# A change to a kernel

A Trainium2 kernel in raw Bass. Each change is traced through the code before it is run; then its result is given, and at the end why.

## The inputs

The reference program's inputs, by name, type and shape:

~~~text
x: float32 [3125, 128]
src: int32 [103125]
dst: int32 [103125]
edge_attr_64: float32 [103125, 64]
L0_gnn_W1: float32 [128, 128]
L0_gnn_b1: float32 [128]
L0_gnn_W2: float32 [128, 128]
L0_gnn_b2: float32 [128]
L1_gnn_W_in: float32 [128, 128]
L1_gnn_b_in: float32 [128]
L1_gnn_W_out: float32 [128, 128]
L1_gnn_b_out: float32 [128]
L1_gnn_w_ih: float32 [384, 256]
L1_gnn_w_hh: float32 [384, 128]
L1_gnn_b_ih: float32 [384]
L1_gnn_b_hh: float32 [384]
L2_gnn_u: float32 [64, 64]
L2_gnn_w1: float32 [256, 256]
L2_gnn_b1: float32 [256]
L2_gnn_w2: float32 [256, 256]
L2_gnn_b2: float32 [256]
L2_gnn_w3: float32 [256, 128]
L2_gnn_b3: float32 [128]
L3_gnn_Ws0: float32 [128, 256]
L3_gnn_Wn0: float32 [128, 256]
L3_gnn_b0: float32 [256]
L3_gnn_Ws1: float32 [256, 128]
L3_gnn_Wn1: float32 [256, 128]
L3_gnn_b1: float32 [128]
~~~

## The kernel

This version passes the check below. Parts that the changes do not touch are left out, as marked.

~~~python
from contextlib import ExitStack
import concourse.bass as bass
from concourse import mybir
F32 = mybir.dt.float32
F32R = mybir.dt.float32r
BF16 = mybir.dt.bfloat16
FP16 = mybir.dt.float16
U8 = mybir.dt.uint8
I32 = mybir.dt.int32
ALU = mybir.AluOpType
ACT = mybir.ActivationFunctionType
AX = mybir.AxisListType
N = 3125
E = 103125
D = 128
DE = 64
LO, HI = 125, 25
# ... lines 18 to 37 left out
CH = 392
NC = 8
NP = CH * NC
# ... lines 41 to 50 left out
def gnn_program(nc, x, src, dst, edge_attr, p, out):
    with ExitStack() as ctx:
        def sb(name, shape, dt):
            return ctx.enter_context(nc.sbuf_tensor(name, shape, dt))
        def sem(name):
            return ctx.enter_context(nc.semaphore(name))
        counts = sb("counts", [LO, HI, NP], U8)
        xT = sb("xT", [D, NP], F32)
        eaT = sb("eaT", [D, NP], F32)
        rowb = sb("rowb", [D, NP], F32)
        wa = sb("wa", [D, HI * D], F32)
        wb = sb("wb", [D, HI * D], F32)
        f_hi_all = sb("f_hi", [D, HI, D], F32R)
        f_lo_all = sb("f_lo", [D, HI, D], F32R)
        stage_all = sb("stage", [D, 2 * NP], F32R)
        f_hi, f_lo, stage = f_hi_all[:LO, :, :], f_lo_all[:LO, :, :], stage_all[:LO, :]
        ident = sb("ident", [128, 128], F32)
# ... lines 68 to 74 stand in the diff
        tmp = sb("tmp", [D, 4, CH], F32)
        dis_col = sb("dis_col", [LO, HI], F32)
        in_inv = sb("in_inv", [LO, HI], F32)
        small = sb("small", [D, 16], F32)
        ones_bf = small[:, 11:12].bitcast(BF16)[:, 0:1]
        g_rows_r = sb("g_rows_r", [LO, 2 * D], F32R)[:, :]
        dis_tmp = tmp[:LO, 3, 0:HI]
        dis_rest = tmp[:LO, 3, 32:32 + HI]
        dis_part = tmp[:LO, 3, 64:64 + 3 * HI].bitcast(BF16)[:, 0:3 * HI].rearrange("p (k h) -> p k h", k=3)
        tmp_row = tmp[:LO, :, :].rearrange("p a b -> p (a b)")
        unlike_junk = tmp_row[:, 0:500].bitcast(U8)
        unlike = tmp_row[:, 600:640]
        corner = tmp_row[:, 640:640 + LO]
        bank = [ctx.enter_context(nc.psum_tensor(f"bank{i}", [128, 512], F32)) for i in range(8)]
# ... lines 89 to 92 left out
        before = free[:, 0:GP * NS * 2].bitcast(BF16).rearrange("p (g b) -> p g b", g=GP)
# ... lines 94 to 101 left out
        lists_i = wa[:LO, 0:NQ * 2 * SLOTS].bitcast(I32)
# ... lines 103 to 112 left out
        xT_bf = xT[:, :].bitcast(BF16)
        rowb_bf = rowb[:, :].bitcast(BF16)
        tmp_f = tmp[:, :, :].rearrange("p a b -> p (a b)")
# ... lines 116 to 123 left out
        def carve(n):
            at[0] += n
            return xT[:, at[0] - n:at[0]]
# ... lines 127 to 135 left out
        w_order = [f"wih{i}" for i in range(6)] + [f"whh{i}" for i in range(3)]
        wt = {n: wl1[:, (i + 3) * D:(i + 4) * D] for i, n in enumerate(w_order)}
        gate_w = wl1[:, 3 * D:9 * D]
        gate_pairs = gate_w.rearrange("p (g k n) -> p g k n", g=3, k=2)
        wt["L0_gnn_W1"], wt["L0_gnn_W2"] = wl3[:, 0:D], wl3[:, D:2 * D]
# ... lines 141 to 149 left out
        BIAS_AT, PARTS = 96, 3
        bias_rows = slice(BIAS_AT, BIAS_AT + 2 * PARTS)
        bias_f = wb[bias_rows, 17 * D:20 * D]
        bias_part = wb[bias_rows, 14 * D:17 * D].bitcast(BF16)[:, 0:3 * D]
        bias_bf = wl1[bias_rows, 0:3 * D].bitcast(BF16)[:, 0:3 * D]
        has_edges = eaT[bias_rows, :].bitcast(BF16)[:, 0:NP]
        edge_rows = eaT[bias_rows, :].bitcast(BF16)[:, NP:2 * NP]
        raw = wb[:, 0:11 * D].rearrange("p (w n) -> p w n", w=11)
# ... lines 158 to 163 stand in the diff
        g_rows = tmp[:LO, 0, 0:2 * D]
        g_idx = small[:LO, 12:13].bitcast(I32)
        g_key_i = small[:LO, 13:14].bitcast(I32)
        g_key = small[:LO, 14:15]
        g_bad = small[:, 6:7]
        g_most = small[:, 8:9]
# ... lines 170 to 173 left out
        s = {n: sem(n) for n in (
            "edges_in x_in w_in const_made last_made starts_made idx_made pool_w dve_w act_w "
            "slots_clean list_made list_t list_kept lo_hot key_hot dst_hot unit_made unit_kept ea_made ea_kept deg_in deg_out "
            "dis_split raw_in raw_t raw_kept xt_made xt_kept f_hi_made f_lo_made nodes_made set_d_ready set_d_used set_a_ready "
            "set_a_used sum_kept fm_done fm_kept fm_more pre_made gate_h norm_t norm_var norm_sd norm_scale norm_za norm_zd "
# ... lines 179 to 185 stand in the diff
        g_rounded = {k: sem(f"g_rounded{k}") for k in (1, 2, 3, 5, 6, 7)}
        g_rows_in = {k: sem(f"g_rows_in{k}") for k in (0, 1, 2, 3, 5, 6, 7)}
        out_done = [sem(f"out_done{b}") for b in range(3)]
        list_in = [sem(f"list_in{q}") for q in range(NQ)]
# ... lines 190 to 193 left out
        class Count:
            def __init__(self):
                self.n = 0
            def next(self):
                self.n += 1
                return self.n
# ... lines 200 to 205 left out
        def chunk(c):
            return slice(c * CH, (c + 1) * CH) if isinstance(c, int) else bass.ds(c * CH, CH)
# ... lines 208 to 314 left out
        def flag_of(eng):
            eng.wait_ge(s["flag_made"], 2)
# ... lines 317 to 398 left out
        def _(sp):
            def degrees_to_tiles(landed):
                for r in range(2):
                    sp.dma_start(dis_col[:, r:HI - 1:2], deg_d[0:PAIRED].rearrange("(h l r) -> r l h", l=LO, r=2)[r]).then_inc(landed, 16)
                sp.dma_start(dis_col[:, HI - 1:HI], deg_d[PAIRED:N].rearrange("(l a) -> l a", a=1)).then_inc(landed, 16)
# ... lines 404 to 407 left out
            for e in range(NE):
# ... lines 409 to 416 left out
                if e >= X_FROM and (e - X_FROM) % X_EVERY == 0 and (e - X_FROM) // X_EVERY <= PAIRS:
                    h = (e - X_FROM) // X_EVERY * 2
                    a, n = h * LO, min(2, HI - h)
                    sp.dma_start(wa[:LO, h * D:(h + n) * D], x[a:a + n * LO, :].rearrange("(p r) f -> p (r f)", r=n)).then_inc(s["x_in"], 16)
# ... lines 421 to 424 left out
            for r in range(2):
                sp.dma_start(dis_col[:, r:HI - 1:2], deg_d[0:PAIRED].rearrange("(h l r) -> r l h", l=LO, r=2)[r]).then_inc(s["deg_in"], 16)
# ... lines 427 to 435 left out
            sp.dma_start(dis_col[:, HI - 1:HI], deg_d[PAIRED:N].rearrange("(l a) -> l a", a=1)).then_inc(s["deg_in"], 16)
# ... lines 437 to 443 left out
            sp.wait_ge(s["fold_kept"], 2)
# ... lines 445 to 450 left out
            sp.wait_ge(s["gates_done"], 4 * NC - 2)
# ... lines 452 to 468 left out
        def _(pool):
# ... lines 470 to 479 left out
            nc.gpsimd.memset(cols[:, C_EPS:C_EPS + 1], EPS).then_inc(s["const_made"], 1)
# ... lines 481 to 498 left out
            pool.wait_ge(s["flag_part"], 1)
# ... lines 500 to 520 left out
        def _(act):
            def col_load(c, ap, n):
                act.dma_start(cols[0:ap.shape[0] // n, c:c + n], ap.rearrange("(k p) -> p k", k=n)).then_inc(s["w_in"], 16)
# ... lines 524 to 536 left out
            act.dma_start(cols[0:DE, C_U:C_U + 1], p["L2_gnn_u"][0:1, :].rearrange("a f -> f a")).then_inc(s["w_in"], 16)
            col_load(C_BIN, p["L1_gnn_b_in"], 1)
            col_load(C_BOUT, p["L1_gnn_b_out"], 1)
            act.dma_start(wt["L0_gnn_W1"], p["L0_gnn_W1"]).then_inc(s["w_in"], 16)
            act.dma_start(wt["L0_gnn_W2"], p["L0_gnn_W2"]).then_inc(s["w_in"], 16)
            act.wait_ge(s["const_made"], 7)
            nc.scalar.activation(small[:, 10:11], mean_w[:, :], ACT.Copy).then_inc(s["act_w"], 1)
            def keep_lists(q):
                for k, kept in enumerate((lo_list, key_list)):
                    act.wait_ge(s["list_t"], 2 * q + 2)
                    nc.scalar.activation(kept[:, q * QL:(q + 1) * QL, :],
                                         bank[7][:, :].bitcast(BF16)[:, k * 256:(k + 1) * 256].rearrange("p (j c) -> p c j", j=2)[:, 0:QL, :],
                                         ACT.Copy).then_inc(s["list_kept"], 1)
# ... lines 550 to 559 left out
            for g in range(NGP):
                for u, (ug, i, n) in enumerate(UNITS):
# ... lines 562 to 565 left out
                    nc.scalar.activation(counts[:, :, d0:d0 + n * BW],
                                         bank[u % UB][:LO, 0:n * BK].rearrange("p (d h) -> p h d", h=HI), ACT.Copy).then_inc(s["unit_kept"], 1)
# ... lines 568 to 571 left out
                nc.scalar.activation(eaT[0:DE + 1, 2 * g * EW:(2 * g + ne) * EW], bank[5 + g % 2][0:DE + 1, 0:ne * EW], ACT.Copy).then_inc(s["ea_kept"], 1)
# ... lines 573 to 575 left out
            for i, (g, n) in enumerate(GROUPS):
                act.wait_ge(s["xt_made"], i + 1)
                nc.scalar.activation(at_nodes(xT[:, g * LO:(g + n) * LO], n), by_node(bank[4 + i % 4][:, 0:n * LO], n), ACT.Copy).then_inc(s["xt_kept"], 1)
# ... lines 579 to 581 left out
            for g in range(3):
                n = 4 if g < 2 else 1
                act.wait_ge(s["raw_t"], g + 1)
                nc.scalar.activation(wl1[:, (3 + 4 * g) * D:(3 + 4 * g + n) * D], bank[g][:, 0:n * D], ACT.Copy).then_inc(s["raw_kept"], 1)
            xn = wa[:LO, :].rearrange("p (h f) -> p h f", h=HI)
            for i, (g, n) in enumerate(GROUPS):
                act.wait_ge(s["nodes_made"], i + 1)
                nc.scalar.activation(f_hi[:, g:g + n, :], xn[:, g:g + n, :], ACT.Copy).then_inc(s["f_hi_made"], 1)
            def keep_row(i):
                for k, (g, n) in enumerate(GROUPS):
                    act.wait_ge(s["row_made"], NGR * i + k + 1)
                    nc.scalar.activation(at_nodes(rowb[:, g * LO:(g + n) * LO], n), by_node(bank[4 + k % 4][:, 0:n * LO], n), ACT.Copy).then_inc(s["row_kept"], 1)
            act.wait_ge(s["fold_made"], 3)
# ... lines 595 to 600 stand in the diff
                m = h * 2 + u // 2
                act.wait_ge(s["set_a_used"], pair * 4 + (16 * q + m + 1))
                nc.scalar.activation(set_buffer(u, m), counts[:, SETS[u][0]:sum(SETS[u]), chunk(c)], ACT.Copy).then_inc(s["set_a_ready"], 1)
            def rest_of_sum(q, done=()):
# ... lines 605 to 609 left out
            def upper_halves(i):
                for k, (g, n) in enumerate(GROUPS):
                    act.wait_ge(s["nodes_made"], (1, 2)[i == 4] * NGR + k + 1)
                    nc.scalar.activation(f_hi[:, g:g + n, :], bank[4 + k % 4][:LO, 0:n * D].rearrange("p (h f) -> p h f", h=n),
                                         ACT.Copy).then_inc(s["f_hi_made"], 1)
            def deviations(i, part):
                n = n_place(i, part)
                act.wait_ge(s["norm_var"], parts_until(i, part))
                nc.scalar.activation(n["sd"], n["var"], ACT.Sqrt, bias=cols[:LO, C_EPS:C_EPS + 1], scale=1.0 / D).then_inc(s["norm_sd"], 1)
            def scaled(i, k):
# ... lines 620 to 625 left out
                for h in range(n):
                    last = nc.scalar.activation(z_group(i, k)[:, h, :], bank[NORM_BANK[i][k]][:LO, h * D:(h + 1) * D], ACT.Identity,
                                                scale=p["scale"][:, o + h:o + h + 1], bias=p["shift"][:, o + h:o + h + 1])
                last.then_inc(s["norm_za"], 1)
            def keep_back(i, k):
                g, n = GROUPS[k]
                act.wait_ge(s["norm_back"], NGR * i + k + 1)
                nc.scalar.activation(at_nodes(xT[:, g * LO:(g + n) * LO], n), by_node(bank[BACK_BANK[i][k]][:, 0:n * LO], n), ACT.Copy).then_inc(s["xt_a"], 1)
            def high_part(i, k):
                g, n = GROUPS[k]
                wait_scaled(act, i, k)
                nc.scalar.activation(f_hi[:, g:g + n, :], z_group(i, k), ACT.Copy).then_inc(s["f_hi_made"], 1)
            act.wait_ge(s["w_in"], 14 * 16)
            rest_of_sum(0)
            for c in range(NC):
                act.wait_ge(s["fm_done"], c + 1)
                nc.scalar.activation(wa[:, chunk(c)], bank[c % 2][:, 0:CH], ACT.Relu, bias=cols[:, C_B1:C_B1 + 1]).then_inc(s["fm_kept"], 1)
# ... lines 643 to 654 left out
            with act.If(taken):
                act.wait_ge(s["g_redo"], R_TILES + 4)
                nc.scalar.activation(n_whole("sd")[:, 0:20], n_whole("var")[:, 0:20], ACT.Sqrt, bias=cols[:LO, C_EPS:C_EPS + 1], scale=1.0 / D).then_inc(s["g_redo"], 1)
# ... lines 658 to 678 left out
            for c in range(NC):
                act.wait_ge(s["gates_done"], 4 * c + 1)
                if c >= 1:
                    act.wait_ge(s["gate_y"], c)
                nc.scalar.activation(tmp[:, 0, :], bank[0][:, 0:CH], ACT.Sigmoid, bias=cols[:, C_BR:C_BR + 1]).then_inc(s["gate_r"], 1)
                act.wait_ge(s["gates_done"], 4 * c + 2)
                nc.scalar.activation(tmp[:, 1, :], bank[1][:, 0:CH], ACT.Sigmoid, bias=cols[:, C_BZ:C_BZ + 1]).then_inc(s["gate_z"], 1)
                if c == 6:
                    scaled(1, 0)
                    scaled(1, 1)
                if c == 7:
# ... lines 690 to 696 stand in the diff
            def hidden(st, c):
                act.wait_ge(s["l2_h2" if st else "l2_h1"], c + 1)
                if c >= 2:
                    act.wait_ge(s["l2_y" if st else "l2_h2"], c - 1)
                bcol = C_L2B2 if st else C_L2BU
                for m in range(2):
                    last = nc.scalar.activation(l2_hidden(st, c, m), bank[2 * st + m][:, 0:CH], ACT.Identity, bias=cols[:, bcol + m:bcol + m + 1])
                last.then_inc(s["l2_b2" if st else "l2_b1"], 1)
            act.wait_ge(s["bu_made"], 1)
# ... lines 706 to 737 left out
            for c in range(NC):
                act.wait_ge(s["l3_h"], c + 1)
                for m in range(2):
                    last = nc.scalar.activation((wb, eaT)[m][:, chunk(c)], bank[2 * (c % 2) + m][:, 0:CH], ACT.Relu,
                                                bias=cols[:, C_L3B0 + m:C_L3B0 + m + 1])
# ... lines 743 to 758 left out
            with act.If(taken):
                act.wait_ge(s["g_redo"], R_NODES + 4)
                nc.scalar.activation(n_whole("sd"), n_whole("var"), ACT.Sqrt, bias=cols[:LO, C_EPS:C_EPS + 1], scale=1.0 / D).then_inc(s["g_redo"], 1)
        @block.vector
        def _(dve):
            landed = Count()
# ... lines 765 to 769 left out
            def compare(q0, q1):
                for g in range(GP):
                    nc.vector.tensor_scalar(before[:, g, q0:q1], block_no[:, q0:q1], last_dst[:, g:g + 1], None, ALU.is_gt).then_inc(s["before_made"], 1)
            def list_starts(q):
# ... lines 774 to 776 left out
                dve.wait_ge(s["dve_w"], landed.next())
                nc.vector.tensor_scalar(list_idx[:QL, q:q + 1], first_edge[:, q:q + 1], float(E - SLOTS), None, ALU.min).then_inc(s["idx_made"], 1)
            def edge_starts(b):
                q0, q1 = INDEX_BANKS[b]
                e0, e1 = q0 // BW, -(-q1 // BW)
                nc.vector.tensor_scalar(starts_f[:, e0:e1], bank[b][0:1, 0:q1 - q0:BW], float(GE), float(E - ECAP), ALU.mult, ALU.min).then_inc(s["dve_w"], 1)
                nc.vector.tensor_scalar(ends_f[:, e0:e1], bank[b][0:1, 0:q1 - q0:BW], 1.0, float(NG), ALU.add, ALU.min).then_inc(s["dve_w"], 1)
                dve.wait_ge(s["dve_w"], landed.next())
                nc.vector.tensor_copy(starts_i[:, e0:e1], starts_f[:, e0:e1]).then_inc(s["starts_made"], 1)
                landed.next()
            def make_lists(q):
# ... lines 788 to 790 left out
                nc.vector.tensor_scalar(half_i, l_src, -0.5, 0.5, ALU.add, ALU.mult).then_inc(s["dve_w"], 1)
                nc.vector.tensor_scalar(hi_i, l_src, 0.5 - LO, 0.5 / LO, ALU.add, ALU.mult).then_inc(s["dve_w"], 1)
                nc.vector.tensor_scalar(dst_25, l_dst, float(HI), key_base[:LO, q:q + 1], ALU.mult, ALU.add).then_inc(s["dve_w"], 1)
                for _ in range(3):
                    landed.next()
                dve.wait_ge(s["dve_w"], landed.n)
                nc.vector.scalar_tensor_tensor(half_i, l_src, -float(PAIRED // 2), half_i, ALU.add, ALU.max).then_inc(s["dve_w"], 1)
                nc.vector.scalar_tensor_tensor(dst_25, hi_i, 2.0, dst_25, ALU.mult, ALU.add).then_inc(s["dve_w"], 1)
# ... lines 799 to 802 left out
                dve.wait_ge(s["dve_w"], landed.n)
                nc.vector.scalar_tensor_tensor(src_odd, half_i, -2.0, l_src, ALU.mult, ALU.add).then_inc(s["dve_w"], 1)
                nc.vector.scalar_tensor_tensor(list_bf[:, q % 2, 0, :], hi_i, -float(LO), half_i, ALU.mult, ALU.add).then_inc(s["list_made"], 1)
                dve.wait_ge(s["dve_w"], landed.next())
# ... lines 807 to 814 left out
            nc.vector.tensor_tensor(unsorted, dst_i, dst_next, ALU.is_gt).then_inc(s["dve_w"], 1)
            dve.wait_ge(s["dve_w"], landed.n + 1)
            nc.vector.tensor_reduce(g_bad[:LO, :], unsorted, AX.X, ALU.max).then_inc(s["dve_w"], 1)
# ... lines 818 to 825 left out
            dve.wait_ge(s["dve_w"], landed.n)
            nc.vector.scalar_tensor_tensor(spans[:, 1:NE + 1], ends_f[:, 1:NE + 1], float(GE), starts_f[:, 0:NE], ALU.mult, ALU.subtract).then_inc(s["dve_w"], 1)
            dve.wait_ge(s["dve_w"], landed.next())
            nc.vector.tensor_reduce(g_most[0:1, :], spans[:, 1:NE + 1], AX.X, ALU.max).then_inc(s["dve_w"], 1)
# ... lines 830 to 832 left out
            dve.wait_ge(s["dve_w"], landed.n)
            nc.vector.scalar_tensor_tensor(g_bad[0:1, :], g_most[0:1, :], float(ECAP), g_bad[0:1, :], ALU.is_gt, ALU.max).then_inc(s["dve_w"], 1)
            landed.next()
            for g in range(NGP):
# ... lines 837 to 849 left out
                if g == NQ:
                    nc.vector.tensor_tensor(crowded[:QL, :], lists_i.rearrange("p (q s) -> p q s", q=NQ)[:, :, SLOTS - 1], past_block[:QL, :],
                                            ALU.is_lt).then_inc(s["dve_w"], 1)
                    dve.wait_ge(s["dve_w"], landed.next())
                    nc.vector.scalar_tensor_tensor(crowded[:QL, :], list_idx[:QL, :], float(E - SLOTS), crowded[:QL, :], ALU.is_ge, ALU.is_lt).then_inc(s["dve_w"], 1)
                    dve.wait_ge(s["dve_w"], landed.next())
                    nc.vector.tensor_reduce(g_most[:LO, :], crowded[:QL, :], AX.X, ALU.max).then_inc(s["dve_w"], 1)
                    dve.wait_ge(s["dve_w"], landed.next())
                    nc.vector.tensor_tensor(g_bad[:LO, :], g_bad[:LO, :], g_most[:LO, :], ALU.max).then_inc(s["flag_part"], 1)
# ... lines 859 to 871 left out
            nc.vector.memset(rowb[:, N:NP], 0.0).then_inc(s["pads_made"], 1)
            nc.vector.memset(xT[:, N:NP], 0.0).then_inc(s["pads_made"], 1)
            dve.wait_ge(s["deg_in"], 48)
            nc.vector.tensor_reduce(g_most[:LO, :], dis_col[:, :], AX.X, ALU.max).then_inc(s["dve_w"], 1)
            dve.wait_ge(s["dve_w"], landed.next())
            nc.vector.tensor_scalar(g_most[:LO, :], g_most[:LO, :], 120.0, None, ALU.is_gt).then_inc(s["dve_w"], 1)
            dve.wait_ge(s["dve_w"], landed.next())
            nc.vector.tensor_tensor(g_any[:LO, :], g_most[:LO, :], g_bad[:LO, :], ALU.max).then_inc(s["flag_part"], 1)
            dve.wait_ge(s["flag_made"], 1)
            nc.vector.tensor_scalar(g_flag, bank[3][0:1, 0:1], 0.0, None, ALU.is_gt).then_inc(s["flag_made"], 1)
            taken = flag_of(dve)
            general_one_hots(dve, 0, taken, lambda c: nc.vector.tensor_copy(eaT[0:DE + 1, chunk(c)], bank[c][0:DE + 1, 0:CH]))
            with dve.If(taken):
                dve.wait_ge(s["deg_again"], 64)
            nc.vector.tensor_scalar(in_inv[:, :], dis_col[:, :], 1.0, None, ALU.max).then_inc(s["dve_w"], 1)
            dve.wait_ge(s["dve_w"], landed.next())
            nc.vector.reciprocal(in_inv[:, :], in_inv[:, :]).then_inc(s["in_ready"], 1)
            nc.vector.tensor_scalar(dis_col[:, :], dis_col[:, :], 1.0, None, ALU.min).then_inc(s["dve_w"], 1)
            dve.wait_ge(s["dve_w"], landed.next())
            dve.wait_ge(s["sqrt_made"], 1)
            nc.vector.tensor_tensor(dis_col[:, :], dis_col[:, :], dis_tmp[:, :], ALU.mult).then_inc(s["dis_ready"], 1)
            dve.wait_ge(s["dis_ready"], 1)
            xn = wa[:LO, :].rearrange("p (h f) -> p h f", h=HI)
            dve.wait_ge(s["xt_kept"], NGR)
            for i, (g, n) in enumerate(GROUPS):
                nc.vector.tensor_tensor(xn[:, g:g + n, :], xn[:, g:g + n, :],
                                        dis_col[:, g:g + n].rearrange("p (h a) -> p h a", a=1).to_broadcast([LO, n, D]),
                                        ALU.mult).then_inc(s["nodes_made"], 1)
            def conv(q, pair, off, u):
                m = off * 3 + u // 2
                dve.wait_ge(s["set_d_used"], pair * 6 + (24 * q + m + 1))
                nc.vector.tensor_copy(set_buffer(u, m), counts[:, SETS[u][0]:sum(SETS[u]), chunk(pair * 2 + off)]).then_inc(s["set_d_ready"], 1)
# ... lines 904 to 906 left out
            nc.vector.tensor_copy(dis_part[:, 0, :], dis_col[:, :]).then_inc(s["dis_split"], 1)
            dve.wait_ge(s["dis_split"], 1)
            nc.vector.tensor_tensor(dis_rest, dis_col[:, :], dis_part[:, 0, :], ALU.subtract).then_inc(s["dis_split"], 1)
# ... lines 910 to 919 left out
                                        ALU.subtract).then_inc(s["f_lo_made"], 1)
            dve.wait_ge(s["const_made"], 7)
            for m, a in ((C_MIN, BIAS_AT), (C_MOUT, BIAS_AT + PARTS)):
                nc.vector.tensor_reduce(cols[:, m:m + 1], ident[:, a:a + PARTS], AX.X, ALU.add)
            nc.vector.tensor_reduce(cols[:, C_MID:C_MID + 1], ident[:, BIAS_AT:BIAS_AT + 2 * PARTS].rearrange("p (k n) -> p k n", k=2)[:, :, 1:3], AX.XY, ALU.add)
            nc.vector.tensor_reduce(cols[:, C_LOW:C_LOW + 1], ident[:, BIAS_AT + 2:BIAS_AT + 2 * PARTS:PARTS], AX.X, ALU.add).then_inc(s["masks_made"], 1)
            dve.wait_ge(s["bias_kept"], 1)
            dve.wait_ge(s["masks_made"], 1)
            mid, low = cols[bias_rows, C_MID:C_MID + 1], cols[bias_rows, C_LOW:C_LOW + 1]
            for m in (mid, low):
                nc.vector.tensor_copy(bias_part, bias_f).then_inc(s["bias_split"], 1)
                dve.wait_ge(s["bias_split"], 1 if m is mid else 3)
                nc.vector.scalar_tensor_tensor(bias_f if m is mid else bias_bf, bias_part, m, bias_f, ALU.mult, ALU.subtract).then_inc(s["bias_split"], 1)
                dve.wait_ge(s["bias_split"], 2 if m is mid else 4)
            def neighbour_sum(q, dest, more=None, then=None, unrolled=False, first_last=True, squared=False, early=None):
                def keep(pair, off):
                    c = pair * 2 + off
                    if squared:
                        nc.vector.tensor_tensor(rowb[:, chunk(c)], rowb[:, chunk(c)], rowb[:, chunk(c)], ALU.mult).then_inc(s["rowb_sq"], 1)
                        dve.wait_ge(s["rowb_sq"], c + 1)
                    dve.wait_ge(s["set_d_used"], pair * 6 + (24 * q + 3 * off + 3 + 2))
                    kept = dest(c) if callable(dest) else dest[:, chunk(c)]
                    nc.vector.tensor_tensor(kept, bank[off][:, 0:CH], rowb[:, chunk(c)], ALU.mult).then_inc(s["sum_kept"], 1)
# ... lines 943 to 971 left out
            def statistics(i, k):
# ... lines 973 to 979 left out
                landed.next()
            def variances(i, part):
                n = n_place(i, part)
                even, odd = n["stats"][:, :, 1], n["stats"][:, :, 4]
                dve.wait_ge(s["dve_w"], landed.n)
# ... lines 985 to 987 left out
                dve.wait_ge(s["dve_w"], landed.next())
                nc.vector.tensor_tensor(n["gap"], n["gap"], n["gap"], ALU.mult).then_inc(s["dve_w"], 1)
                dve.wait_ge(s["dve_w"], landed.next())
                nc.vector.scalar_tensor_tensor(n["var"], n["gap"], D / 4.0, n["var"], ALU.mult, ALU.add).then_inc(s["norm_var"], 1)
            def scales(i, part):
# ... lines 993 to 995 left out
                dve.wait_ge(s["dve_w"], landed.next())
# ... lines 997 to 1008 left out
            def keep_back(i, k):
                g, n = GROUPS[k]
                dve.wait_ge(s["norm_back"], NGR * i + k + 1)
                nc.vector.tensor_copy(at_nodes(xT[:, g * LO:(g + n) * LO], n), by_node(bank[BACK_BANK[i][k]][:, 0:n * LO], n)).then_inc(s["xt_d"], 1)
# ... lines 1013 to 1016 left out
            def sum_times_factor(k, dest):
                general_one_hots(dve, k, taken,
                                 lambda c: nc.vector.tensor_tensor(dest[:, chunk(c)], bank[c][:, 0:CH], rowb[:, chunk(c)], ALU.mult))
            dve.wait_ge(s["row_kept"], NGR)
            dve.wait_ge(s["pads_made"], 2)
            def compared(j):
# ... lines 1023 to 1028 left out
                if g is not None:
                    own = counts[:, 2 * h:2 * h + 2, 2 * LO * g + r:2 * LO * (g + n):2].rearrange("p q (g l) -> p g l q", l=LO)
                    nc.vector.scalar_tensor_tensor(junk.rearrange("p (g l q) -> p g l q", g=n, q=2), turned, 0.0, own, ALU.add, ALU.not_equal,
                                                   accum_out=unlike[:, j:j + 1]).then_inc(s["unlike_made"], 1)
                else:
                    for q in range(2):
                        own = counts[:, 2 * h + q:2 * (h + n):2, PAIRED:N]
                        last = nc.vector.scalar_tensor_tensor(junk[:, q * n * LO:(q + 1) * n * LO].rearrange("p (g l) -> p g l", g=n), turned[:, :, :, q], 0.0, own,
                                                              ALU.add, ALU.not_equal, accum_out=unlike[:, j + 2 * q:j + 2 * q + 1])
                    last.then_inc(s["unlike_made"], 1)
            def look(q, c):
                for j in looks(q, c):
                    compared(j)
                if (q, c) == (0, 0):
                    dve.wait_ge(s["corner_made"], 2)
# ... lines 1044 to 1049 stand in the diff
                nc.vector.tensor_tensor(g_odd[:LO, :], g_odd[:LO, :], g_any[:LO, :], ALU.max).then_inc(s["odd_made"], 1)
                dve.wait_ge(s["flag_odd"], 1)
                nc.vector.tensor_scalar(g_flag_odd, bank[2][0:1, 0:1], 0.0, None, ALU.is_gt).then_inc(s["flag_odd"], 1)
            nc.vector.memset(unlike, 0.0).then_inc(s["dve_w"], 1)
            landed.next()
            nc.vector.tensor_copy(corner, counts[:, HI - 1, PAIRED:N]).then_inc(s["corner_made"], 1)
            dve.wait_ge(s["dve_w"], landed.n)
            neighbour_sum(0, wb, unrolled=True, early=lambda c: look(0, c))
            sum_times_factor(1, wb)
            for c in range(NC):
                dve.wait_ge(s["fm_kept"], c + 1)
                nc.vector.tensor_tensor(wa[:, chunk(c)], wa[:, chunk(c)], rowb[:, chunk(c)], ALU.mult).then_inc(s["fm_more"], 1)
            first_sets(1)
            lower_halves(1)
            def with_input(c):
                return nc.vector.scalar_tensor_tensor(wa[:, chunk(c)], wb[:, chunk(c)], cols[:, C_B2:C_B2 + 1], xT[:, chunk(c)], ALU.add, ALU.add)
            def general_with_input(c):
                nc.vector.tensor_tensor(wb[:, chunk(c)], bank[c][:, 0:CH], rowb[:, chunk(c)], ALU.mult).then_inc(s["g_redo"], 1)
                dve.wait_ge(s["g_redo"], c + 1)
                return with_input(c)
            def first_norm(c):
# ... lines 1071 to 1077 left out
                if c == 7:
                    variances(0, 1)
                    scales(0, 1)
                look(1, c)
# ... lines 1082 to 1089 stand in the diff
            general_one_hots(dve, 2, taken, general_with_input)
            with dve.If(taken):
                nc.vector.tensor_copy(set_buffer(0, 0), counts[:, SETS[0][0]:sum(SETS[0]), chunk(0)]).then_inc(s["g_redo"], 1)
                dve.wait_ge(s["g_redo"], R_TILES)
                wait_scaled(dve, 0, 3)
                all_stats = tmp[:LO, 3, 0:6 * 20].rearrange("p (h s) -> p h s", s=6)
# ... lines 1096 to 1133 left out
            low_part(0, 2, 6)
            def back_in_sum(c):
                if c in (2, 4, 6):
                    keep_back(0, c - 1)
# ... lines 1138 to 1144 stand in the diff
            odd_kind = flag_of_odd(dve)
            general_one_hots(dve, 4, odd_kind, lambda c: nc.vector.tensor_copy(wb[:, chunk(c)], bank[c][:, 0:CH]))
            with dve.If(odd_kind):
                nc.vector.tensor_scalar(edge_rows, rowb[bias_rows, :], cols[bias_rows, C_MIN:C_MIN + 1], None, ALU.mult).then_inc(s["odd_w"], 1)
                dve.wait_ge(s["odd_w"], 1)
                nc.vector.scalar_tensor_tensor(edge_rows, wb[bias_rows, 0:NP], cols[bias_rows, C_MOUT:C_MOUT + 1], edge_rows, ALU.mult, ALU.add).then_inc(s["odd_w"], 1)
                dve.wait_ge(s["odd_w"], 2)
                nc.vector.tensor_scalar(wb[:, 0:NP], wb[:, 0:NP], 1.0, None, ALU.max).then_inc(s["odd_w"], 1)
# ... lines 1153 to 1159 stand in the diff
            for c in range(NC):
                dve.wait_ge(s["gates_done"], 4 * c + 3)
                dve.wait_ge(s["gate_r"], c + 1)
                nc.vector.scalar_tensor_tensor(tmp[:, 2, :], bank[3][:, 0:CH], cols[:, C_BHH + 2:C_BHH + 3], tmp[:, 0, :], ALU.add, ALU.mult).then_inc(s["gate_h"], 1)
                if c in (3, 4, 5):
                    statistics(1, c - 3)
                if c == 5:
                    variances(1, 0)
                    dve.wait_ge(s["l2_bias"], 1)
                    nc.vector.tensor_tensor(cols[:, C_L2BU:C_L2BU + 2], cols[:, C_L2B1:C_L2B1 + 2], bank[7][:, 0:2], ALU.add).then_inc(s["bu_made"], 1)
# ... lines 1170 to 1173 left out
                dve.wait_ge(s["gates_done"], 4 * c + 4)
                dve.wait_ge(s["gate_h"], c + 1)
                nc.vector.tensor_tensor(tmp[:, 2, :], tmp[:, 2, :], bank[2][:, 0:CH], ALU.add).then_inc(s["gate_t"], 1)
                dve.wait_ge(s["gate_n"], c + 1)
                dve.wait_ge(s["gate_z"], c + 1)
                nc.vector.tensor_tensor(tmp[:, 0, :], xT[:, chunk(c)], tmp[:, 3, :], ALU.subtract).then_inc(s["dve_w"], 1)
                dve.wait_ge(s["dve_w"], landed.next())
                nc.vector.tensor_tensor(tmp[:, 0, :], tmp[:, 0, :], tmp[:, 1, :], ALU.mult).then_inc(s["dve_w"], 1)
                dve.wait_ge(s["dve_w"], landed.next())
                nc.vector.tensor_tensor(tmp[:, 0, :], tmp[:, 0, :], tmp[:, 3, :], ALU.add).then_inc(s["dve_w"], 1)
                dve.wait_ge(s["dve_w"], landed.next())
                nc.vector.tensor_tensor(wa[:, chunk(c)], tmp[:, 0, :], xT[:, chunk(c)], ALU.add).then_inc(s["gate_y"], 1)
# ... lines 1186 to 1248 left out
            def general_with_state(c):
                nc.vector.tensor_tensor(wa[:, chunk(c)], bank[c][:, 0:CH], rowb[:, chunk(c)], ALU.mult).then_inc(s["g_redo"], 1)
# ... lines 1251 to 1267 left out
            def result(c):
                nc.vector.tensor_tensor(wa[:, chunk(c)], wa[:, chunk(c)], tmp[:, 1 + c % 2, :], ALU.add).then_inc(s["y_made"], 1)
# ... lines 1270 to 1276 left out
            with dve.If(taken):
                for c in range(NC):
                    dve.wait_ge(s["g_redo"], R_SUMS + NC)
                    nc.vector.scalar_tensor_tensor(wa[:, chunk(c)], bank[c][:, 0:CH], cols[:, C_L3B1:C_L3B1 + 1], wa[:, chunk(c)], ALU.add, ALU.add).then_inc(s["g_redo"], 1)
# ... lines 1281 to 1306 left out
        def _(pe):
            mm = nc.tensor.matmul
# ... lines 1309 to 1311 left out
            for b, (q0, q1) in enumerate(INDEX_BANKS):
                for g in range(GP):
                    pe.wait_ge(s["before_made"], GP * b + g + 1)
                    last = mm(bank[b][:, 0:q1 - q0], ones_bf[:LO, :].to_broadcast([LO, D]), before[:, g, q0:q1], start=g == 0, stop=g == GP - 1)
# ... lines 1316 to 1327 left out
            for g in range(NGP):
# ... lines 1329 to 1331 left out
                for u, (ug, i, n) in enumerate(UNITS):
# ... lines 1333 to 1336 left out
                    for b in range(n):
                        for j in range(2):
                            last = mm(bank[u % UB][:, b * BK:(b + 1) * BK], oh_lo[r][:, i + b, :, j], oh_key[r][:, i + b, :, j], start=(j == 0), stop=(j == 1))
# ... lines 1340 to 1345 left out
                for k, e in enumerate(edge_blocks(g)):
                    pe.wait_ge(ea_ready[e % RE], 16 * (e // RE + 1))
                    for j in range(TE):
                        last = mm(bank[5 + r][0:DE + 1, k * EW:(k + 1) * EW], ea_in[e % RE][:, j, 0:DE + 1], oh_dst[r][:, k * TE + j, :], start=(j == 0), stop=(j == TE - 1))
# ... lines 1350 to 1355 left out
            xn = wa[:LO, :].rearrange("p (h f) -> p h f", h=HI)
# ... lines 1357 to 1362 left out
            pe.wait_ge(s["flag_part"], 2)
            mm(bank[3][0:1, 0:1], g_any[:LO, :], mean_w[:LO, 0:1], start=True, stop=True).then_inc(s["flag_made"], 1)
# ... lines 1365 to 1367 left out
            for g in range(3):
                n = 4 if g < 2 else 1
                for i in range(n):
                    last = nc.tensor.transpose(bank[g][:, i * D:(i + 1) * D], raw[:, 2 + 4 * g + i, :], ident[:, :])
# ... lines 1372 to 1377 stand in the diff
                    last.then_inc(s["fold_made"], 1)
            for g in range(3):
                for k in range(2):
                    last = mm(bank[2][:, g * D:(g + 1) * D], bias_w[:, k, :], wt[f"wih{2 * g + k}"], start=(k == 0), stop=(k == 1))
            last.then_inc(s["fold_made"], 1)
            def sum_chunk(q, t, h, between=None, looking=False):
                for u, (first, n) in enumerate(SETS):
# ... lines 1385 to 1403 left out
                    for k in range(n):
                        mm(bank[h][:, 0:CH], f_hi[:, first + k, :], rhs[:, k, :], start=(first + k == 0), stop=False)
                        last = mm(bank[h][:, 0:CH], f_lo[:, first + k, :], rhs[:, k, :], start=False, stop=(first + k == HI - 1))
# ... lines 1407 to 1454 left out
            def back_group(i, k):
                g, n = GROUPS[k]
                wait_scaled(pe, i, k)
                if i == 1 and k == 0:
                    pe.wait_ge(s["bu_made"], 1)
# ... lines 1460 to 1477 left out
            for c in range(NC):
# ... lines 1479 to 1483 left out
                mm(bank[c % 2][:, 0:CH], wt["L0_gnn_W1"], wb[:, chunk(c)], start=True, stop=True).then_inc(s["fm_done"], 1)
            node_tiles(1, lambda o, n: mm(o, wa[:, n], wt["L0_gnn_W2"], start=True, stop=True), "fm_more")
# ... lines 1486 to 1506 left out
            for c in range(NC):
                if c == NC - 1:
                    pe.wait_ge(s["odd_made"], 1)
                    mm(bank[2][0:1, 0:1], g_odd[:LO, :], mean_w[:LO, 0:1], start=True, stop=True).then_inc(s["flag_odd"], 1)
                sum_chunk(2, c // 2, c % 2, back_in_sum, looking=True)
# ... lines 1512 to 1523 stand in the diff
                        pe.wait_ge(s["gate_r"], c)
                    input_gates(c, 0, two_sums)
                    if c:
                        pe.wait_ge(s["gate_z"], c)
                    input_gates(c, 1, two_sums)
                    if c:
                        pe.wait_ge(s["gate_h"], c)
                    mm(bank[3][:, 0:CH], wt["whh2"], xT[:, chunk(c)], start=True, stop=True).then_inc(s["gates_done"], 1)
                    if c:
                        pe.wait_ge(s["gate_t"], c)
                    input_gates(c, 2, two_sums)
# ... lines 1535 to 1537 left out
                    if c == 4:
                        pe.wait_ge(s["l2w_in"], 64)
                        for m in range(2):
                            last = mm(bank[7][:, m:m + 1], l2w1u[:, m * D:(m + 1) * D], cols[0:DE, C_U:C_U + 1], start=True, stop=True)
                        last.then_inc(s["l2_bias"], 1)
# ... lines 1543 to 1549 stand in the diff
            with pe.If(odd_kind):
                inputs_there()
                for k in ODD:
                    general_products(pe, k, None, [])
# ... lines 1554 to 1558 left out
            def hidden1(c):
                if c >= 1:
                    pe.wait_ge(s["l2_b1"], c)
                wait_back(pe, 1, ((c + 1) * CH - 1) // (4 * LO))
                for m in range(2):
                    mm(bank[m][:, 0:CH], l2w1x[:, m * D:(m + 1) * D], xT[:, chunk(c)], start=True, stop=False)
                    last = mm(bank[m][:, 0:CH], l2w1a[:, m * D:(m + 1) * D], eaT[0:DE, chunk(c)], start=False, stop=True)
                last.then_inc(s["l2_h1"], 1)
            def hidden2(c):
                pe.wait_ge(s["l2_a1"], c + 1)
                if c >= 1:
                    pe.wait_ge(s["l2_b2"], c)
                else:
                    pe.wait_ge(s["l2w_in"], 80)
                for m in range(2):
                    for k in range(2):
                        last = mm(bank[2 + m][:, 0:CH], l2w2[:, k, m * D:(m + 1) * D], l2_hidden(0, c, k), start=(k == 0), stop=(k == 1))
                last.then_inc(s["l2_h2"], 1)
            def result(c):
# ... lines 1578 to 1580 left out
                for k in range(2):
                    last = mm(bank[4][:, 0:CH], l2w3[:, k, :], l2_hidden(1, c, k), start=(k == 0), stop=(k == 1))
# ... lines 1583 to 1675 left out
~~~

## The check

Each version is built for the chip and then run in the instruction-level simulator with its race detector on. The run must end, and the outputs must be finite and agree with the reference within bounds. A version can fail by a data race, a semaphore race, a deadlock, NaN or inf, wrong values, a read of memory that it has not written, or a refusal by the build. The simulator fills memory that was never written with NaN and refuses most reads of bytes that still belong to an earlier tile.

## Change 1, to the kernel above

~~~diff
--- before.py
+++ after.py
@@ -68,7 +68,7 @@
         ident_bf = sb("ident_bf", [128, 128], BF16)
         ident_h = sb("ident_h", [128, 128], FP16)
         mean_w = sb("mean_w", [D, 1], F32)
-        cols = sb("cols", [D, 28], F32)
+        cols = sb("cols", [D, 32], F32)
         wl1 = sb("wl1", [D, 12 * D], F32)
         wl3 = sb("wl3", [D, 8 * D], F32)
         n_small = wl1[:LO, 192:336]
@@ -158,6 +158,7 @@
         C_B1, C_B2, C_BIH, C_BHH, C_L2B1, C_L2B2, C_L2B3, C_L3B0, C_L3B1, C_U, C_L2BU = \
             0, 1, 2, 5, 8, 10, 12, 13, 15, 16, 17
         C_BR, C_BZ, C_EPS = 19, 20, 21
+        C_BN, C_BF, FOLD_AT = 28, 29, 400
         C_BIN, C_BOUT, C_MIN, C_MOUT, C_MID, C_LOW = 22, 23, 24, 25, 26, 27
         one_hot = stage[:, 0:NP]
         node_no = stage[:, NP:2 * NP]
@@ -179,7 +180,7 @@
             "norm_back xt_a xt_d g_redo row_made row_kept dis_ready in_ready pads_made y_made "
             "unlike_t unlike_made corner_made odd_made flag_odd odd_w ws_out ws_made ws_again gates_done gate_r gate_z gate_t gate_n gate_y "
             "l2w_in l2_bias l2_h1 l2_a1 l2_h2 l2_a2 l2_y l3_h l3_hk l3_y pad_made l3w_in rowb_sq bias_w_made bias_kept "
-            "bias_split fold_made fold_kept masks_made ind_made l2_b1 l2_b2 bu_made flag_part flag_made "
+            "bias_split fold_made fold_kept masks_made l2_b1 l2_b2 bu_made flag_part flag_made "
             "g_table_made g_key_made g_hot g_used g_kept o_table_made o_key_made o_hot o_used o_kept deg_again g_idx_seen before_made before_summed next_in sqrt_made"
         ).split()}
         g_loaded = [sem(f"g_loaded{k}") for k in range(8)]
@@ -595,6 +596,7 @@
             nc.scalar.activation(bias_f, bank[2][bias_rows, 0:3 * D], ACT.Copy).then_inc(s["bias_kept"], 1)
             for k, (g, n) in enumerate(((0, 4), (4, 2))):
                 nc.scalar.activation(wl1[:, (3 + g) * D:(3 + g + n) * D], bank[k][:, 0:n * D], ACT.Copy).then_inc(s["fold_kept"], 1)
+            nc.scalar.activation(cols[:, C_BF:C_BF + 3], bank[1][:, FOLD_AT:FOLD_AT + 3], ACT.Copy).then_inc(s["fold_kept"], 1)
             keep_row(0)
             def widen_set(q, pair, h, u):
                 c = pair * 2 + h
@@ -690,7 +692,7 @@
                     scaled(1, 2)
                     keep_back(1, 0)
                 act.wait_ge(s["gate_t"], c + 1)
-                nc.scalar.activation(tmp[:, 3, :], tmp[:, 2, :], ACT.Tanh, bias=cols[:, C_BIH + 2:C_BIH + 3]).then_inc(s["gate_n"], 1)
+                nc.scalar.activation(tmp[:, 3, :], tmp[:, 2, :], ACT.Tanh, bias=cols[:, C_BN:C_BN + 1]).then_inc(s["gate_n"], 1)
                 if c == 5:
                     deviations(1, 0)
             nc.scalar.activation(small[:, 0:1], mean_w[:, :], ACT.Sqrt)
@@ -1044,6 +1046,10 @@
                     nc.vector.scalar_tensor_tensor(corner, bank[4][:LO, 0:LO], 0.0, counts[:, HI - 1, PAIRED:N], ALU.add, ALU.not_equal,
                                                    accum_out=unlike[:, 39:40]).then_inc(s["corner_made"], 1)
             def all_looked():
+                nc.vector.tensor_reduce(g_most[:LO, :], dis_col[:, :], AX.X, ALU.min).then_inc(s["dve_w"], 1)
+                dve.wait_ge(s["dve_w"], landed.next())
+                nc.vector.tensor_scalar(unlike[:, 38:39], g_most[:LO, :], 0.0, None, ALU.is_le).then_inc(s["dve_w"], 1)
+                dve.wait_ge(s["dve_w"], landed.next())
                 dve.wait_ge(s["unlike_made"], len(ALIKE))
                 nc.vector.tensor_reduce(g_odd[:LO, :], unlike, AX.X, ALU.max).then_inc(s["dve_w"], 1)
                 dve.wait_ge(s["dve_w"], landed.next())
@@ -1082,8 +1088,6 @@
                 if c == 0:
                     dve.wait_ge(s["ws_out"], 16)
                     nc.vector.tensor_tensor(gate_pairs[:, :, 0, :], gate_pairs[:, :, 0, :], gate_pairs[:, :, 1, :], ALU.add).then_inc(s["ws_made"], 1)
-                if c == 1:
-                    nc.vector.tensor_scalar(has_edges, rowb[bias_rows, :], 0.0, None, ALU.is_gt).then_inc(s["ind_made"], 1)
             def input_added(c):
                 nc.vector.scalar_tensor_tensor(wa[:, chunk(c)], tmp[:, 2, :], cols[:, C_B2:C_B2 + 1], xT[:, chunk(c)], ALU.add, ALU.add).then_inc(s["y_made"], 1)
             neighbour_sum(1, lambda c: tmp[:, 2, :], input_added, 2, unrolled=True, early=first_norm)
@@ -1138,7 +1142,11 @@
                 look(2, c)
                 if c == 6:
                     all_looked()
+            dve.wait_ge(s["fold_kept"], 3)
             nc.vector.tensor_tensor(cols[:, C_BR:C_BZ + 1], cols[:, C_BIH:C_BIH + 2], cols[:, C_BHH:C_BHH + 2], ALU.add).then_inc(s["dve_w"], 1)
+            nc.vector.tensor_tensor(cols[:, C_BN:C_BN + 1], cols[:, C_BIH + 2:C_BIH + 3], cols[:, C_BF + 2:C_BF + 3], ALU.add)
+            dve.wait_ge(s["dve_w"], landed.next())
+            nc.vector.tensor_tensor(cols[:, C_BR:C_BZ + 1], cols[:, C_BR:C_BZ + 1], cols[:, C_BF:C_BF + 2], ALU.add).then_inc(s["dve_w"], 1)
             dve.wait_ge(s["dve_w"], landed.next())
             neighbour_sum(2, wa, unrolled=True, first_last=False, squared=True, early=back_in_sum)
             sum_times_factor(3, wa)
@@ -1153,7 +1161,9 @@
                 dve.wait_ge(s["odd_w"], 3)
                 nc.vector.reciprocal(wb[:, 0:NP], wb[:, 0:NP]).then_inc(s["odd_w"], 1)
                 dve.wait_ge(s["odd_w"], 4)
-                nc.vector.tensor_scalar(has_edges, edge_rows, 0.0, None, ALU.is_gt).then_inc(s["odd_w"], 1)
+                nc.vector.tensor_scalar(has_edges, edge_rows, 0.0, None, ALU.is_gt)
+                nc.vector.tensor_copy(cols[:, C_BN:C_BN + 1], cols[:, C_BIH + 2:C_BIH + 3])
+                nc.vector.tensor_tensor(cols[:, C_BR:C_BZ + 1], cols[:, C_BIH:C_BIH + 2], cols[:, C_BHH:C_BHH + 2], ALU.add).then_inc(s["odd_w"], 1)
                 dve.wait_ge(s["odd_w"], 5)
             general_one_hots(dve, 5, odd_kind,
                              lambda c: nc.vector.tensor_tensor(wb[:, chunk(c)], bank[c][:, 0:CH], wb[:, chunk(c)], ALU.mult))
@@ -1372,6 +1382,9 @@
                 last.then_inc(s["raw_t"], 1)
             pe.wait_ge(s["raw_kept"], 3)
             pe.wait_ge(s["bias_w_made"], 1)
+            for g in range(3):
+                for k in range(2):
+                    mm(bank[1][:, FOLD_AT + g:FOLD_AT + g + 1], wt[f"wih{2 * g + k}"], cols[:, C_BIN + k:C_BIN + k + 1], start=(k == 0), stop=(k == 1))
             for i in range(6):
                 last = mm(bank[i // 4][:, i % 4 * D:(i % 4 + 1) * D], raw[:, i % 2, :], wt[f"wih{i}"], start=True, stop=True)
                 if i in (3, 5):
@@ -1512,12 +1525,14 @@
             general_products(pe, 3, taken, [("sum_kept", 3 * NC), ("xt_a", 4), ("xt_d", 3)])
             odd_kind = flag_of_odd(pe)
             def input_gates(c, g, two_sums):
-                mm(bank[g][:, 0:CH], wt[f"wih{2 * g}"], wa[:, chunk(c)], start=True, stop=False)
+                last = mm(bank[g][:, 0:CH], wt[f"wih{2 * g}"], wa[:, chunk(c)], start=True, stop=not two_sums and g == 2)
                 if two_sums:
                     mm(bank[g][:, 0:CH], wt[f"wih{2 * g + 1}"], wb[:, chunk(c)], start=False, stop=False)
                 if g < 2:
-                    mm(bank[g][:, 0:CH], wt[f"whh{g}"], xT[:, chunk(c)], start=False, stop=False)
-                mm(bank[g][:, 0:CH], bias_bf[:, g * D:(g + 1) * D], has_edges[:, chunk(c)], start=False, stop=True).then_inc(s["gates_done"], 1)
+                    last = mm(bank[g][:, 0:CH], wt[f"whh{g}"], xT[:, chunk(c)], start=False, stop=not two_sums)
+                if two_sums:
+                    last = mm(bank[g][:, 0:CH], bias_bf[:, g * D:(g + 1) * D], has_edges[:, chunk(c)], start=False, stop=True)
+                last.then_inc(s["gates_done"], 1)
             def gates(two_sums):
                 for c in range(NC):
                     if c:
@@ -1543,7 +1558,6 @@
                     if c in (6, 7):
                         back_group(1, c - 6)
             def inputs_there():
-                pe.wait_ge(s["ind_made"], 1)
                 pe.wait_ge(s["ws_made"], 1)
                 pe.wait_ge(s["sum_kept"], 3 * NC)
                 wait_back_all(pe, 0)
~~~

### Trace

1. The hunks in order:
- `cols` grows from 28 to 32 F32 columns.
- New names `C_BN, C_BF, FOLD_AT = 28, 29, 400`.
- Semaphore `ind_made` leaves the list.
- ACT: a copy of `bank[1][:, 400:403]` to `cols[:, 29:32]`, third increment of `fold_kept`.
- ACT: the Tanh bias becomes `cols[:, 28:29]`.
- DVE `all_looked`: a min of `dis_col` into `g_most`, a compare into `unlike[:, 38:39]`, two `dve_w` increments and two waits.
- DVE `first_norm`: the write of `has_edges` with its `ind_made` increment goes.
- DVE before `neighbour_sum(2, ...)`: wait `fold_kept` 3, a write of `C_BN`, a second add on `C_BR:C_BZ+1`.
- DVE odd branch: `C_BN`, `C_BR`, `C_BZ` written again without the fold; the `odd_w` increment moves to the last instruction.
- PE: six one-column matmuls into `bank[1]` columns 400..402.
- PE `input_gates`: the `has_edges` product only for `two_sums`; new `stop` and `last`.
- PE `inputs_there`: the `ind_made` wait goes.

2. Indices. `C_BF:C_BF + 3` is 29:32, the end of the widened tile. `C_BN` is 28, and the highest old index is `C_LOW` 27, so nothing overlaps. Columns 400:403 lie inside a 512-column bank, away from products i=4 and i=5, which take `bank[1]` columns 0:256. Growth is 16 bytes per partition.

3. Are the new matmuls' operands ready and correct? `wt["wih0".."wih5"]` is `wl1` blocks 3 to 8, written by the `raw_kept` copies (g=0 blocks 3-6, g=1 blocks 7-10); PE waits `raw_kept` 3. The weights are overwritten only by the `fold_kept` copies, after `fold_made` 3, so all six matmuls read unfolded weights. The moving operand is `cols[:, 22]` or `cols[:, 23]`, loaded by `col_load(C_BIN, ...)` and `col_load(C_BOUT, ...)`. PE's printed order is `pe.wait_ge(s["bias_w_made"], 1)`. The maker of `bias_w` is left out. No other printed line uses those two columns, so it is the natural reader of them and would need `w_in` first. The wait therefore probably carries the loads; this stays a small uncertainty.

4. Do the one-column groups accumulate properly? For g=0: k=0 starts at column 400, k=1 adds at once. For g=1 the start at 401 clears the bank's bits, but column 400 is complete, and the Trainium skill's PSUM page says a start clears bits, not data. Then i=4 and i=5 start in columns 0:256 and leave 400..402 intact. The previous contents of `bank[1]` were copied out by `raw_kept` 2, already waited. The result is the sum over k of wih{2g+k}.T times its bias, which equals a row of the old `mm(bank[2], bias_w[:, k, :], wt[...])` summed over both biases. F32 operands and an N=1 output match the form of the existing `l2_bias` product.

5. Does ACT read finished columns? It waits `fold_made` 3. The first two increments are on i=3 and i=5, both after the new matmuls, and the third on the last bias product. Matmuls complete in program order according to the Trainium skill's TensorE page, so the columns are there.

6. Can PE overwrite `bank[1]` before the added copy, which follows the second `fold_kept`? If a hidden PE wait stops at 2, it would not cover this copy. The next printed users: the row products go to `bank[4 + k % 4]`, as `keep_row` shows, and `sum_chunk(0, 0, 0)` fills `bank[0]`; `bank[1]` is h=1, the second chunk. The first chunk accumulates all sets. `conv` counts 3 DVE sets per chunk and `widen_set` 2 ACT sets. `widen_set` is defined after `keep_row(0)`, hence called after the new copy. So PE needs ACT sets issued after the copy before it finishes chunk 0. It also needs the rows: seven row groups on four banks need `row_kept` from ACT, again after it. ACT's queue is strict FIFO by the Trainium skill, and in-order ACT increments carry the order. The printed lines close this, though `sum_chunk`'s waits at 1385 to 1403 are left out.

7. `fold_kept` now reaches 3. `sp.wait_ge(s["fold_kept"], 2)` still means both weight copies done, since one engine makes all three increments in order. SP's later use concerns `wl1`, not `cols`. DVE's wait for 3 comes far later and nothing ACT does before the third copy depends on that late DVE point, so no cycle.

8. DVE bias arithmetic. First add writes 19:21 and increments `dve_w`; the unsignalled add writes 28 from 4 and 31; `landed.next()` wait; second add reads 19:21 and 29:31 and increments; the retained `landed.next()` wait. Two increments, two counts. The read after write on `C_BR` is waited. `C_BN` has no increment of its own, but its next reader is ACT's Tanh for chunk 0, after `gate_t` 1, which DVE increments much later. Sigmoid needs `gates_done`, which needs `sum_kept` 3*NC from DVE after the second add. Both are ordered through later DVE completions.

9. `all_looked`. `dis_col` is [125, 25], final since `dis_ready`. It holds min(deg, 1) times a root factor, so zero marks a node without edges. Reduce: `dve_w` +1, wait; compare reads `g_most`, +1, wait; then the old reduce over `unlike` with its own pair. The counts stay level. `unlike` was zeroed and waited before `neighbour_sum(0, ...)`. Is column 38 taken? The corner takes 39; `ALIKE`'s numbering is left out. A clash would lose a mismatch count in that column alone, which matters only for an asymmetric graph whose mismatches sit there. DVE writes both, so it is not a cross-engine race. `unlike` sits at `tmp_row` 600:640, which is `tmp[:, 1, 208:248]`, clear of `tmp[:, 2, :]` used by the sum in between.

10. Gates without `two_sums`. For g=0 and 1: wih start, whh with stop True and the increment. For g=2: one matmul, start and stop True, incremented. Each call still gives one `gates_done`; with the whh2 product that is 4 per chunk, as `4 * c + 4` expects. The bias formerly multiplied by `has_edges` is now in `C_BR`, `C_BZ`, `C_BN`; in this path the new compare assures all nodes have edges, so the factor was 1. Tanh sees i_n plus fold plus C_BIH+2, outside the reset product, as before.

11. With `two_sums`: wih pair, whh stop False, then `has_edges` with stop. `has_edges` is written in the odd branch before `odd_w` 5. The biases are put back there, so nothing counts twice. PE's odd products in `ODD` feed `general_one_hots(dve, 5, ...)`, which DVE does after the `odd_w` 5 wait, so the gates follow those writes provided the elided waits on its outcome stand. The `C_BR` overwrite comes after the waited second add.

12. Removal of `ind_made`: its increment and its only printed wait both go. Without it, `has_edges` is unwritten on the ordinary path, but only the `two_sums` product reads it. Rows 96:102 of `eaT` are next written in full by the L3 Relu copies before use there.

13. Weighing. No certain fault was found. The riskiest new access is ACT's late read of `bank[1]` columns 400:403 against PE's chunk 1 sums; it is closed by `widen_set` and `keep_row(0)` coming after it on ACT. Remaining doubts are the hidden maker of `bias_w` and column 38. The forecast is a pass; failing that, a race around step 6 or step 3.

Verdict before the run: it passes the check (chance of passing: 83 in 100).

### Result

The version passed the check. It also gave the right result on a Trainium2 chip.

## Why change 1 passed

A near version failed with a data race:

~~~text
PsumBankConflict: PSUM bank conflict (core 0): DVE READ(bank1) and the earlier Activation READ(bank1) both use PSUM bank 1, partitions 0-31, and nothing orders them: the earlier instruction is Activation instruction #364 and engine DVE is only synchronized with Activation instructions through #362.
Prior Instruction I-2615 : ACT Activation out=[dt.float32@wl1_set+896:[[1536, 128], [1, 256]]] in=[dt.float32@bank1_set:[[512, 128], [1, 256]], 0, 1, 0] func=ActivationFunctionType.Copy  update:S[fold_kept]++1
Current Instruction I-3944 : DVE TensorCopy wait:S[bias_kept]>=1 out=[dt.float32@cols_set+29:[[32, 128], [1, 3]]] in=[dt.float32@bank1_set+400:[[512, 128], [1, 3]]]  update:S[dve_w]++1
~~~

From that version to this one:

~~~diff
--- before.py
+++ after.py
@@ -597,4 +597,5 @@
             for k, (g, n) in enumerate(((0, 4), (4, 2))):
                 nc.scalar.activation(wl1[:, (3 + g) * D:(3 + g + n) * D], bank[k][:, 0:n * D], ACT.Copy).then_inc(s["fold_kept"], 1)
+            nc.scalar.activation(cols[:, C_BF:C_BF + 3], bank[1][:, FOLD_AT:FOLD_AT + 3], ACT.Copy).then_inc(s["fold_kept"], 1)
             keep_row(0)
             def widen_set(q, pair, h, u):
@@ -926,6 +927,4 @@
             nc.vector.tensor_reduce(cols[:, C_LOW:C_LOW + 1], ident[:, BIAS_AT + 2:BIAS_AT + 2 * PARTS:PARTS], AX.X, ALU.add).then_inc(s["masks_made"], 1)
             dve.wait_ge(s["bias_kept"], 1)
-            nc.vector.tensor_copy(cols[:, C_BF:C_BF + 3], bank[1][:, FOLD_AT:FOLD_AT + 3]).then_inc(s["dve_w"], 1)
-            landed.next()
             dve.wait_ge(s["masks_made"], 1)
             mid, low = cols[bias_rows, C_MID:C_MID + 1], cols[bias_rows, C_LOW:C_LOW + 1]
@@ -1144,4 +1143,5 @@
                 if c == 6:
                     all_looked()
+            dve.wait_ge(s["fold_kept"], 3)
             nc.vector.tensor_tensor(cols[:, C_BR:C_BZ + 1], cols[:, C_BIH:C_BIH + 2], cols[:, C_BHH:C_BHH + 2], ALU.add).then_inc(s["dve_w"], 1)
             nc.vector.tensor_tensor(cols[:, C_BN:C_BN + 1], cols[:, C_BIH + 2:C_BIH + 3], cols[:, C_BF + 2:C_BF + 3], ALU.add)
~~~

The easiest place to break was the read of `bank[1][:, FOLD_AT:FOLD_AT + 3]`. Those columns share bank 1 with the columns that ACT reads in the k=1 trip of the `fold_kept` copies, `bank[k][:, 0:n * D]` with n=2.

The near version read them on DVE, after `dve.wait_ge(s["bias_kept"], 1)` alone. ACT increments `bias_kept` before both `fold_kept` copies, so that wait orders neither. The message says this: the earlier access is Activation instruction #364, with `update:S[fold_kept]++1`, and DVE is synchronized only through #362. Both accesses are reads and their columns are disjoint. The rule comes from the message and from the Trainium skill's PSUM page: two engines on one bank and quadrant at once collide, reads against reads included.

In the passing version ACT does the read itself, directly after that copy, so bank 1 has one reader engine there. DVE touches only `cols` in SBUF, after `dve.wait_ge(s["fold_kept"], 3)`, which the third ACT copy alone completes. PE's order holds too: ACT waits `fold_made` 3, and the new matmuls come before the increments at i=3 and i=5.

The trace in hindsight. The forecast was right. Steps 5 and 7 decided it: ACT reads after `fold_made` 3, and DVE uses the result after `fold_kept` 3. Step 3 is false in one word: the weights are not overwritten only by the `fold_kept` copies, because DVE's add into `gate_pairs[:, :, 0, :]` in `first_norm` also writes `wih0`, `wih2` and `wih4`. That add comes later, after `neighbour_sum(0, ...)`, so the step's conclusion stands. Step 13 ranked ACT's late read against PE's later sums as the riskiest access; the near version's run shows DVE against ACT on bank 1, which the trace never raised.

Step 6 rested on the left-out waits of `sum_chunk`, step 3 on the left-out maker of `bias_w`, and step 9 on the left-out numbering of `ALIKE`. The simulator pass settles the first two for its race detector on this run. Column 38 is not settled by a correct output; the odd case is not shown as run.

To carry over. When a few columns are added to a PSUM bank that another engine is already draining, check that the new reader is the same engine or is ordered after that drain, as by a wait for its increment: disjoint columns and two reads still collide.
